# A change to a kernel

A Trainium2 kernel in raw Bass. Each change is traced through the code before it is run; then its result is given, and at the end why.

## The inputs

From the reference program:

~~~python
kernel_name = 'mk_macaron_d1_jaxref_r8_663ae5'
_drawn_inputs = setup_inputs
def setup_inputs(seed: int=0):
    np.random.seed(seed)
    _w = jnp.asarray
    def _L0_attn_setup():
        import jax, jax.numpy as jnp
        import numpy as np
        import math
        DIM_EMB = 128
        DIM_QK = 128
        DIM_V = 128
        NORM_FACT = 1.0 / math.sqrt(DIM_EMB)
        key = jax.random.key(seed)
        k0, k1, k2, k3 = jax.random.split(key, 4)
        x = jax.random.normal(k0, (4, 512, DIM_EMB), dtype=jnp.float32)
        s = 1.0 / math.sqrt(DIM_EMB)
        Wq = jax.random.uniform(k1, (DIM_QK, DIM_EMB), jnp.float32, -s, s)
        Wk = jax.random.uniform(k2, (DIM_QK, DIM_EMB), jnp.float32, -s, s)
        Wv = jax.random.uniform(k3, (DIM_V, DIM_EMB), jnp.float32, -s, s)
        return {'x': x, 'Wq': Wq, 'Wk': Wk, 'Wv': Wv}
    _L0_attn_in = _L0_attn_setup()
    def _L0_ffn_setup():
        import jax, jax.numpy as jnp
        import numpy as np
        TOP_K = 8
        key = jax.random.key(seed)
        ks = jax.random.split(key, 6)
        B, S, D, F, E = (2, 128, 128, 64, 64)
        x = jax.random.normal(ks[0], (B, S, D), dtype=jnp.float32)
        centroids = jax.random.normal(ks[1], (E, D), dtype=jnp.float32) * 0.05
        expert_biases = jnp.zeros((E,), dtype=jnp.float32)
        Ws_up = jax.random.normal(ks[2], (D, F), dtype=jnp.float32) / np.sqrt(D)
        Ws_down = jax.random.normal(ks[3], (F, D), dtype=jnp.float32) / np.sqrt(F)
        W_up = jax.random.normal(ks[4], (E, D, F), dtype=jnp.float32) / np.sqrt(D)
        W_down = jax.random.normal(ks[5], (E, F, D), dtype=jnp.float32) / np.sqrt(F)
        return {'x': x, 'centroids': centroids, 'expert_biases': expert_biases, 'Ws_up': Ws_up, 'Ws_down': Ws_down, 'W_up': W_up, 'W_down': W_down}
    _L0_ffn_in = _L0_ffn_setup()
    _d = {'L0_attn_x': _L0_attn_in['x'], 'L0_attn_Wq': _L0_attn_in['Wq'], 'L0_attn_Wk': _L0_attn_in['Wk'], 'L0_attn_Wv': _L0_attn_in['Wv'], 'L0_ffn_centroids': _L0_ffn_in['centroids'], 'L0_ffn_expert_biases': _L0_ffn_in['expert_biases'], 'L0_ffn_Ws_up': _L0_ffn_in['Ws_up'], 'L0_ffn_Ws_down': _L0_ffn_in['Ws_down'], 'L0_ffn_W_up': _L0_ffn_in['W_up'], 'L0_ffn_W_down': _L0_ffn_in['W_down']}
    _x0 = _d['L0_attn_x']
    _d['L0_attn_x'] = jax.random.normal(jax.random.fold_in(jax.random.key(seed), 1), (1, 2048, 128), dtype=_x0.dtype)
    del _x0
    return _d
def setup_inputs(seed=0):
    import zlib
    import numpy as np
    out = dict(_drawn_inputs(seed))
    spreads = {'L0_ffn_expert_biases': (0.0, 0.1)}
    factors = {}
    for name, (base, spread) in spreads.items():
        noise = np.random.default_rng([zlib.crc32(name.encode()), seed]).standard_normal(out[name].shape)
        drawn = base * np.exp(spread * noise) if base else spread * noise
        out[name] = jnp.asarray(drawn.astype(out[name].dtype))
    for name, factor in factors.items():
        out[name] = (out[name] * factor).astype(out[name].dtype)
    return out
~~~

## The kernel

This version passes the check below. Parts that the changes do not touch are left out, as marked.

~~~python
from contextlib import ExitStack
import concourse.bass as bass
from concourse import mybir
F32 = mybir.dt.float32
F32R = mybir.dt.float32r
ALU = mybir.AluOpType
ACT = mybir.ActivationFunctionType
AX = mybir.AxisListType.X
P = 128
CH = 512
TPC = CH // P
EPS = 1e-5
TOP = 8
LAG = 3
# ... lines 15 to 21 stand in the diff
    T, D = x_d.shape
    E = cent_d.shape[1]
    F = wsup_d.shape[1]
    assert D == P and 2 * F == P and 2 * E == P and T % CH == 0
    NT = T // P
    NCH = T // CH
    PAIRS = E // 2
    UNITS = PAIRS + 1
    NQ = NT // GT
    GW = GT * P
    KB = T // CH
    NORM = 1.0 / float(D) ** 0.5
    NR = 4
    WP = 8
    PW = E * F // WP
    SP = 4
    x_v = x_d.rearrange("(t p) d -> p t d", p=P)
    out_v = out_d.rearrange("(t p) d -> p t d", p=P)
    with ExitStack() as ctx:
        def sb(name, shape, dt=F32, stack=ctx):
            return stack.enter_context(nc.sbuf_tensor(name, shape, dt))
        def sem(name):
            return ctx.enter_context(nc.semaphore(name))
        x = sb("x", [P, NT, D])
        ident = sb("ident", [P, P])
        spread = sb("spread", [P, E], F32R)
        wup = [sb("wup_hi", [P, E * F], F32R), sb("wup_lo", [P, E * F], F32R)]
        wdn = [sb("wdn_hi", [P, PAIRS, D], F32R), sb("wdn_lo", [P, PAIRS, D], F32R)]
        early = ctx.enter_context(ExitStack())
        xnT_b = [sb("xnT_hi_b", [P, 2, CH], F32R, early)]
        xn_b, cwT_b1 = sb("xn_b", [P, TPC, D], F32, early), sb("cwT_b1", [P, CH], F32R, early)
        xnT_b.append(sb("xnT_lo_b", [P, 2, CH], F32R, early))
        biased_b, aff_b = sb("biased_b", [P, TPC, E], F32, early), sb("aff_b", [P, TPC, E], F32, early)
# ... lines 55 to 57 left out
        v = [sb("v_hi", [P, NT, D], F32R), sb("v_lo", [P, NT, D], F32R)]
        SM = E + F + 3 * D
        small = [sb("small_hi", [P, SM], F32R), sb("small_lo", [P, SM], F32R)]
        wsdn = [sb("wsdn_hi", [F, D], F32R), sb("wsdn_lo", [F, D], F32R)]
        bias = sb("bias", [P, E])
        mhalf = sb("mhalf", [P, TPC])
        cen = [s[:, 0:E] for s in small]
        wsup = [s[:, E:E + F] for s in small]
        wq, wk, wv = ([s[:, E + F + i * D:E + F + (i + 1) * D] for s in small] for i in range(3))
        cwT_0 = sb("cwT_0", [P, CH], F32R)
        stat = sb("stat", [P, 2, TPC, 6])
        mv = sb("mv", [P, 2, TPC, 2])
        rs = sb("rs", [P, 2, 4, TPC])
        rec = sb("rec", [P, TPC, E])
        sil = sb("sil", [P, TPC, E])
        rest = sb("rest", [P, TPC, E])
        top = sb("top", [P, TPC, TOP])
        wsum = sb("wsum", [P, 2, TPC])
        cw2 = sb("cw2", [P, TPC, 2 * E])
        ffn = ctx.enter_context(ExitStack())
        xnT_a = [sb("xnT_hi_a", [P, 2, CH], F32R, ffn), sb("xnT_lo_a", [P, 2, CH], F32R, ffn)]
        xn_a, cwT_a1 = sb("xn_a", [P, TPC, D], F32, ffn), sb("cwT_a1", [P, CH], F32R, ffn)
        biased_a, aff_a = sb("biased_a", [P, TPC, E], F32, ffn), sb("aff_a", [P, TPC, E], F32, ffn)
        silu = sb("silu", [P, NS, CH], F32, ffn)
        sel = sb("sel", [P, E, F], F32R, ffn)
        gated = sb("gated", [P, NG, CH], F32, ffn)
        with ExitStack() as first:
            raws = sb("raws", [P, SM], F32, first)
            rawd = sb("rawd", [F, D], F32, first)
        gpart = [sb("gpart_hi", [P, NGP, CH], F32R, ffn), sb("gpart_lo", [P, NGP, CH], F32R, ffn)]
        with ExitStack() as first:
            raw = sb("raw", [P, NR, PW], F32, first)
        x2T = [sb("x2T_hi", [P, CH], F32R, ffn), sb("x2T_lo", [P, CH], F32R, ffn)]
        yT = sb("yT", [P, CH], F32, ffn)
        xn2 = sb("xn2", [P, TPC, D], F32, ffn)
        ffn.close()
        xnT, xn, cwT = [xnT_a, xnT_b], [xn_a, xn_b], [[cwT_0, cwT_a1], [cwT_0, cwT_b1]]
        biased, aff = [biased_a, biased_b], [aff_a, aff_b]
        pT = [sb("pT_hi", [P, 2, NT, GW], F32R), sb("pT_lo", [P, 2, NT, GW], F32R)]
# ... lines 97 to 99 left out
        psums = sb("psums", [P, NT, KB])
        pinv = sb("pinv", [P, 2, GT, 2])
        oT = sb("oT", [P, GW])
        bank = [ctx.enter_context(nc.psum_tensor(f"bank{i}", [P, CH], F32)) for i in range(4)]
        lrow = ctx.enter_context(nc.psum_tensor("lrow", [P, 4 * CH], F32))
        hid = [lrow[:, 0:CH], lrow[:, CH:2 * CH]]
        gate = [lrow[:, 2 * CH:3 * CH], lrow[:, 3 * CH:4 * CH]]
        yacc = [bank[0], bank[1]]
        mp, mq = bank[2], bank[3]
        tb, ob = [bank[2], bank[3]], [bank[0], bank[1]]
        s_x = [sem(f"x_in{c}") for c in range(NCH)]
        s_small, s_bias = sem("small_in"), sem("bias_in")
        s_raw = [sem(f"raw_in{i}") for i in range(NR)]
        s_out = sem("out_stored")
        s_pool = sem("pool_step")
        s_id, s_spread = sem("ident_made"), sem("spread_made")
        s_wh, s_wl = sem("small_hi_made"), sem("small_lo_made")
        s_whi = sem("weight_piece_hi")
        s_w = sem("weight_piece_split")
        s_sel = sem("sel_piece_made")
        s_hid, s_gate = sem("hidden_ready"), sem("gate_ready")
        s_silu, s_gated = sem("silu_done"), sem("gated_done")
        s_ghi, s_glo, s_glop = sem("gated_hi_done"), sem("gated_lo_done_dve"), sem("gated_lo_done_pool")
# ... lines 123 to 137 stand in the diff
        def wait_low(eng, U):
            pool = on_pool(U % UNITS)
            eng.wait_ge(s_glop if pool else s_glo, lows(U, pool))
        def flat(t):
            return t[:, :, :].rearrange("p t d -> p (t d)")
        def low_part(eng, U):
            m = P if U % UNITS else F
            eng.wait_ge(s_ghi, U + 1)
            return eng.tensor_tensor(gpart[1][0:m, U % NGP, :], gated[0:m, U % NG, :],
                                     gpart[0][0:m, U % NGP, :].bitcast(F32), ALU.subtract)
# ... lines 148 to 152 left out
        def _(sp):
            for c in range(NCH):
                sp.dma_start(x[:, c * TPC:(c + 1) * TPC, :], x_v[:, c * TPC:(c + 1) * TPC, :]).then_inc(s_x[c], 16)
                if c == 0:
                    for src, lo, n in ((cent_d, 0, E), (wsup_d, E, F), (wq_d, E + F, D),
                                       (wk_d, E + F + D, D), (wv_d, E + F + 2 * D, D)):
                        sp.dma_start(raws[:, lo:lo + n], src).then_inc(s_small, 16)
                    sp.dma_start(rawd[:, :], wsdn_d).then_inc(s_small, 16)
                    sp.dma_start(bias[:, :], bias_d.partition_broadcast(P)).then_inc(s_bias, 16)
# ... lines 162 to 166 left out
            for c in range(NCH):
                sp.wait_ge(e_x, NCH + c + 1)
                sp.dma_start(out_v[:, c * TPC:(c + 1) * TPC, :], x[:, c * TPC:(c + 1) * TPC, :]).then_inc(s_out, 16)
            sp.wait_ge(s_out, 16 * NCH)
        @block.gpsimd
        def _(pool):
            steps = [0]
            def link(ins):
                steps[0] += 1
                ins.then_inc(s_pool, 1)
                pool.wait_ge(s_pool, steps[0])
            def rstd(k, n, stats, done):
                pool.wait_ge(stats, n + 1)
                ve, y, t, r = (rs[:, k, i, :] for i in range(4))
                link(nc.gpsimd.tensor_scalar(ve, mv[:, k, :, 1], EPS, None, ALU.add))
                link(nc.gpsimd.tensor_tensor(y, ve, mhalf[:, :], ALU.pow))
                link(nc.gpsimd.tensor_tensor(t, y, y, ALU.mult))
                link(nc.gpsimd.tensor_tensor(t, t, ve, ALU.mult))
                link(nc.gpsimd.tensor_scalar(t, t, -0.5, 1.5, ALU.mult, ALU.add))
                nc.gpsimd.tensor_tensor(r, y, t, ALU.mult).then_inc(done, 1)
            def piece_lo(k):
                pool.wait_ge(s_whi, k + 1)
                nc.gpsimd.tensor_tensor(piece(k, 1), raw[:, k % NR, :], piece(k, 0).bitcast(F32), ALU.subtract).then_inc(s_w, 1)
            def weights(n):
                pool.wait_ge(p_sil, n + 1)
                pool.wait_ge(p_top, n + 1)
                link(nc.gpsimd.tensor_tensor(rec[:, :, :], rec[:, :, :], sil[:, :, :], ALU.mult))
                nc.gpsimd.tensor_tensor(rec[:, :, :], rec[:, :, :], rest[:, :, :], ALU.mult).then_inc(p_w, 1)
            def normed_weights(n):
                pool.wait_ge(p_inv, n + 1)
                inv = wsum[:, 1, :].unsqueeze(2).to_broadcast([P, TPC, E])
                link(nc.gpsimd.tensor_tensor(cw2[:, :, 0:E].bitcast(F32R), rec[:, :, :], inv, ALU.mult))
                link(nc.gpsimd.tensor_tensor(rec[:, :, :], rec[:, :, :], inv, ALU.mult))
                nc.gpsimd.tensor_tensor(cw2[:, :, E:2 * E], rec[:, :, :], cw2[:, :, 0:E], ALU.subtract).then_inc(p_cw, 1)
            link(nc.gpsimd.memset(ident[:, :], 0.0))
            nc.gpsimd.affine_select(out=ident[:, :], in_=ident[:, :], compare_op=ALU.not_equal, fill=1.0,
                                    base=0, pattern=[[-1, P]], channel_multiplier=1).then_inc(s_id, 1)
            link(nc.gpsimd.memset(mhalf[:, :], -0.5))
            for f in range(2):
                for c in range(NCH):
                    n = f * NCH + c
                    if c == 0:
                        rstd(0, n, p_st, p_rs)
                        if f == 0:
                            for k in range(NR):
                                piece_lo(k)
                        weights(n)
                        normed_weights(n)
                    for u in range(UNITS):
                        if on_pool(u):
                            low_part(nc.gpsimd, n * UNITS + u).then_inc(s_glop, 1)
# ... lines 218 to 230 stand in the diff
        @block.scalar
        def _(act):
            def silu_unit(u, n):
                U = n * UNITS + u
                m = P if u else F
                act.wait_ge(s_hid, U + 1)
                if U >= NS:
                    act.wait_ge(s_gated, U - NS + 1)
                nc.scalar.activation(silu[0:m, U % NS, :], hid[U % 2][0:m, :], ACT.Silu).then_inc(s_silu, 1)
            def hi_unit(u, n):
                U = n * UNITS + u
                m = P if u else F
# ... lines 243 to 245 left out
                nc.scalar.copy(gpart[0][0:m, U % NGP, :], gated[0:m, U % NG, :]).then_inc(s_ghi, 1)
            def pro_hi(n):
                act.wait_ge(p_xT, n + 1)
                nc.scalar.copy(xnT[n // NCH][0][:, n % 2, :], mp[:, :]).then_inc(p_hi, 1)
            def pro_sil(n):
                act.wait_ge(p_affs, n + 1)
                nc.scalar.activation(sil[:, :, :], aff[n // NCH][:, :, :], ACT.Silu).then_inc(p_sil, 1)
            def pro_cwT(n):
                act.wait_ge(p_cwT, n + 1)
                nc.scalar.copy(cwT[n // NCH][n % 2][:, :], mp[:, :]).then_inc(p_cwr, 1)
            def epi_y(n):
                act.wait_ge(s_down, (n + 1) * UNITS)
                if n:
                    act.wait_ge(e_yT, n)
                nc.scalar.mul(yT[:, :], yacc[n % 2][:, :], 0.5).then_inc(e_y, 1)
            def epi_hi(c):
                act.wait_ge(e_xT, c + 1)
                nc.scalar.copy(x2T[0][:, :], mq[:, :]).then_inc(e_hi, 1)
            def epi_proj_hi(c, k):
# ... lines 265 to 284 stand in the diff
                for c in range(NCH):
                    n = f * NCH + c
                    if c == 0:
# ... lines 288 to 297 stand in the diff
                            piece_hi(NR + u // 2)
# ... lines 299 to 317 stand in the diff
                        if f == 0:
                            epi_hi(c)
                            for k in range(3):
                                epi_proj_hi(c, k)
                if f == 0:
                    def exp_bank(t, j):
                        if j == 0:
                            act.wait_ge(a_mx, t + 1)
                        if t:
                            act.wait_ge(a_t, KB * (t - 1) + j + 1)
                        nc.scalar.activation(prow[:, j * CH:(j + 1) * CH], lrow[:, j * CH:(j + 1) * CH], ACT.Exp,
                                             bias=nmax[:, t % 2:t % 2 + 1], accum_out=psums[:, t, j:j + 1]).then_inc(a_exp, 1)
                    def turn_hi(t, q):
# ... lines 331 to 333 left out
                        nc.scalar.copy(pT[0][:, t // GT % 2, 4 * q:4 * q + 4, t % GT * P:(t % GT + 1) * P],
                                       tb[q % 2][:, :].rearrange("p (k n) -> p k n", n=P)).then_inc(a_thi, 1)
                    def o_copy(g):
# ... lines 337 to 339 left out
                        nc.scalar.copy(oT[:, :], ob[g % 2][:, 0:GW]).then_inc(a_oc, 1)
                    for t in range(NT):
                        if t == T_XT:
                            pro_hi(NCH)
                        exp_bank(t, 0)
                        exp_bank(t, 1)
                        turn_hi(t, 0)
                        exp_bank(t, 2)
                        turn_hi(t, 1)
                        exp_bank(t, 3)
                        turn_hi(t, 2)
# ... lines 351 to 358 stand in the diff
            def link(ins):
                steps[0] += 1
                ins.then_inc(s_dve, 1)
                dve.wait_ge(s_dve, steps[0])
            def gate_unit(u, n):
                U = n * UNITS + u
                dve.wait_ge(s_silu, U + 1)
                if U >= NG:
                    dve.wait_ge(s_ghi, U - NG + 1)
                    wait_low(dve, U - NG)
                if u == 0:
                    nc.vector.tensor_copy(gated[0:F, U % NG, :], silu[0:F, U % NS, :]).then_inc(s_gated, 1)
                    return
                R = n * PAIRS + u - 1
                dve.wait_ge(s_gate, R + 1)
                nc.vector.tensor_tensor(gated[:, U % NG, :], silu[:, U % NS, :], gate[R % 2], ALU.mult).then_inc(s_gated, 1)
# ... lines 375 to 419 stand in the diff
                link(nc.vector.tensor_scalar(wsum[:, 0, :], wsum[:, 0, :], 1e-8, None, ALU.add))
                nc.vector.reciprocal(wsum[:, 1, :], wsum[:, 0, :]).then_inc(p_inv, 1)
            def epi_x(n, c):
                dve.wait_ge(e_yT, n + 1)
                nc.vector.tensor_tensor(x[:, c * TPC:(c + 1) * TPC, :], x[:, c * TPC:(c + 1) * TPC, :],
                                        mq[:, :].rearrange("p (t d) -> p t d", d=D), ALU.add).then_inc(e_x, 1)
            def epi_lo(c):
                dve.wait_ge(e_hi, c + 1)
                nc.vector.tensor_tensor(x2T[1][:, :], mq[:, :], x2T[0][:, :].bitcast(F32), ALU.subtract).then_inc(e_lo, 1)
            def epi_proj_lo(c, k):
# ... lines 430 to 436 stand in the diff
            dve.wait_ge(s_x[0], 16)
            stats(0, 0, p_st)
            dve.wait_ge(s_id, 1)
            nc.vector.tensor_tensor(spread[:, :], ident[:, 0:E], ident[:, E:2 * E], ALU.add).then_inc(s_spread, 1)
            dve.wait_ge(s_wh, 2)
            nc.vector.tensor_tensor(small[1][:, :], raws[:, :], small[0][:, :].bitcast(F32), ALU.subtract).then_inc(s_wl, 1)
            nc.vector.tensor_tensor(wsdn[1][:, :], rawd[:, :], wsdn[0][:, :].bitcast(F32), ALU.subtract).then_inc(s_wl, 1)
            dve.wait_ge(s_bias, 16)
            for f in range(2):
                for c in range(NCH):
                    n = f * NCH + c
                    if c == 0:
# ... lines 449 to 475 stand in the diff
                                epi_x(n - 1, c - 1)
# ... lines 477 to 488 stand in the diff
                        if f == 0:
                            epi_stats(c)
                            normed(1, c, c, xn2, e_rs, e_xn)
                            epi_lo(c)
                            for k in range(3):
                                epi_proj_lo(c, k)
                if f == 0:
                    def turn_lo(t, q):
                        dve.wait_ge(a_thi, 4 * t + q + 1)
                        at = (slice(None), t // GT % 2, slice(4 * q, 4 * q + 4), slice(t % GT * P, (t % GT + 1) * P))
                        nc.vector.tensor_tensor(pT[1][at], tb[q % 2][:, :].rearrange("p (k n) -> p k n", n=P),
                                                pT[0][at].bitcast(F32), ALU.subtract).then_inc(a_tlo, 1)
                    def max_bank(t, j):
                        dve.wait_ge(a_l, KB * t + j + 1)
                        return nc.vector.reduce_max(pmax[:, j:j + 1], lrow[:, j * CH:(j + 1) * CH], AX)
# ... lines 504 to 507 left out
                    def inverse(g):
                        link(nc.vector.tensor_reduce(pinv[:, g % 2, :, 0], psums[:, GT * g:GT * (g + 1), :], AX, ALU.add))
                        link(nc.vector.reciprocal(pinv[:, g % 2, :, 1], pinv[:, g % 2, :, 0]))
                        link(nc.vector.tensor_scalar(pinv[:, g % 2, :, 0], pinv[:, g % 2, :, 1], NORM, None, ALU.mult))
                    def add_o(g):
                        dve.wait_ge(a_oT, g + 1)
                        inverse(g)
                        for i in range(GT):
                            ins = nc.vector.scalar_tensor_tensor(
                                out=x[:, GT * g + i, :], in0=ob[g % 2][:, GW + i * P:GW + (i + 1) * P],
                                scalar=pinv[:, g % 2, i, 0:1], in1=x[:, GT * g + i, :], op0=ALU.mult, op1=ALU.add)
                        ins.then_inc(a_x, 1)
                    for t in range(NT):
                        if t == T_XT:
                            normed(0, NCH, 0, xn[1], p_rs, p_xn)
                        for j in range(KB):
                            if t:
                                turn_lo(t - 1, j)
                            ins = max_bank(t, j)
                        link(ins)
                        row_max(t)
                        if t % GT == 1 and t // GT >= 2:
                            add_o(t // GT - 2)
                        if t == T_XT - 1:
                            stats(0, 0, p_st)
# ... lines 533 to 542 stand in the diff
        @block.tensor
        def _(pe):
            def product(out, a, b):
                nc.tensor.matmul(out, a[0], b[1], start=True, stop=False)
                nc.tensor.matmul(out, a[1], b[0], start=False, stop=False)
                return nc.tensor.matmul(out, a[0], b[0], start=False, stop=True)
            def up(u, n):
                U = n * UNITS + u
                if n == 0 and u and (u - 1) % (PAIRS // WP) == 0:
# ... lines 552 to 555 left out
                product(hid[U % 2][0:P if u else F, :], w, [a[:, n % 2, :] for a in xnT[n // NCH]]).then_inc(s_hid, 1)
                if u:
# ... lines 558 to 560 left out
                    if n % NCH == 0 and (u - 1) % (PAIRS // SP) == 0:
                        pe.wait_ge(s_sel, n // NCH * SP + (u - 1) // (PAIRS // SP) + 1)
                    one = sel[:, 2 * u - 2:2 * u, :].rearrange("p e f -> p (e f)")
                    nc.tensor.matmul(gate[R % 2], one, cwT[n // NCH][n % 2][:, :], start=True, stop=True).then_inc(s_gate, 1)
            def down(u, n):
                U = n * UNITS + u
                m = P if u else F
# ... lines 568 to 578 left out
            def turn(src, ps, done):
                for i in range(TPC):
                    ins = nc.tensor.transpose(ps[:, i * P:(i + 1) * P], src[:, i * P:(i + 1) * P], ident[:, :])
                ins.then_inc(done, 1)
            def pro_xT(n):
                pe.wait_ge(p_xn, n + 1)
                if n:
                    pe.wait_ge(p_cwr, n)
                turn(flat(xn[n // NCH]), mp, p_xT)
            def pro_aff(n):
                pe.wait_ge(p_lo, n + 1)
                for i in range(TPC):
                    ins = product(mp[:, i * E:(i + 1) * E], [a[:, n % 2, i * P:(i + 1) * P] for a in xnT[n // NCH]], cen)
                ins.then_inc(p_aff, 1)
            def pro_cw(n):
                pe.wait_ge(p_cw, n + 1)
                turn(flat(cw2), mp, p_cwT)
            def epi_yT(n):
                pe.wait_ge(e_y, n + 1)
                if 0 < n <= NCH:
                    pe.wait_ge(e_prlo, 3 * n)
                elif n:
                    pe.wait_ge(e_x, n)
                turn(yT, mq, e_yT)
            def epi_xT(c):
                pe.wait_ge(e_xn, c + 1)
                turn(flat(xn2), mq, e_xT)
# ... lines 606 to 618 stand in the diff
                for c in range(NCH):
                    n = f * NCH + c
                    if n == 0:
# ... lines 622 to 628 stand in the diff
                        up(u, n)
                        if u >= LAG:
                            down(u - LAG, n)
# ... lines 632 to 651 stand in the diff
                        epi_yT(n)
                        if f == 0:
                            epi_xT(c)
                            for k in range(3):
                                epi_proj(c, k)
                if f == 0:
                    def logits(t, j):
                        if t:
                            pe.wait_ge(a_exp, KB * (t - 1) + j + 1)
                        product(lrow[:, j * CH:(j + 1) * CH], [a[:, t * P:(t + 1) * P] for a in qT],
                                [a[:, j * CH:(j + 1) * CH] for a in kT]).then_inc(a_l, 1)
                    def turn_p(t, q):
                        pe.wait_ge(a_exp, KB * t + q + 1)
                        if 4 * t + q >= 2:
                            pe.wait_ge(a_tlo, 4 * t + q - 1)
# ... lines 667 to 673 stand in the diff
                            if k == 0 and g >= 2:
                                pe.wait_ge(a_x, g - 1)
                            if k % 4 == 0:
                                pe.wait_ge(a_tlo, 4 * (GT * g + GT - 1) + k // 4 + 1)
                            p = [a[:, g % 2, k, :] for a in pT]
                            o = ob[g % 2][:, 0:GW]
                            nc.tensor.matmul(o, v[0][:, k, :], p[1], start=(k == 0), stop=False)
                            nc.tensor.matmul(o, v[1][:, k, :], p[0], start=False, stop=False)
                            ins = nc.tensor.matmul(o, v[0][:, k, :], p[0], start=False, stop=(k == NT - 1))
                            if k == NT - 1:
                                ins.then_inc(a_o, 1)
                    def turn_o(g):
                        pe.wait_ge(a_oc, g + 1)
                        for i in range(GT):
                            ins = nc.tensor.transpose(ob[g % 2][:, GW + i * P:GW + (i + 1) * P],
                                                      oT[:, i * P:(i + 1) * P], ident[:, :])
                        ins.then_inc(a_oT, 1)
                    pe.wait_ge(e_prlo, 3 * NCH)
                    half = NT // GT
                    for t in range(NT):
                        g = t // GT
                        at = t % GT * half
                        for j, n_k in enumerate(SHARE):
# ... lines 697 to 699 left out
                            if j == KB - 1:
                                if t % GT == 1 and g >= 2:
                                    turn_o(g - 2)
                                if t == T_XT:
                                    pe.wait_ge(a_tlo, 4 * (t - 1) + 3)
                                    pro_xT(NCH)
                                if t == T_AFF:
                                    pe.wait_ge(a_tlo, 4 * (t - 1) + 3)
                                    pro_aff(NCH)
                            if g:
                                weigh(g - 1, range(at, at + n_k))
# ... lines 711 to 720 stand in the diff
    import concourse.bacc as bacc
    from concourse.bass_utils import run_bass_kernel_spmd as run
    x = np.asarray(L0_attn_x)
    b, s, d = x.shape
    w_up, w_down = np.asarray(L0_ffn_W_up), np.asarray(L0_ffn_W_down)
    e, _, f = w_up.shape
    arrays = {
        "x": x.reshape(b * s, d),
        "w_up": w_up.transpose(1, 0, 2).reshape(d, e * f),
# ... lines 730 to 734 left out
        "wq": np.asarray(L0_attn_Wq).T,
        "wk": np.asarray(L0_attn_Wk).T,
        "wv": np.asarray(L0_attn_Wv).T,
# ... lines 738 to 745 left out
~~~

## The check

Each version is built for the chip and then run in the instruction-level simulator with its race detector on. The run must end, and the outputs must be finite and agree with the reference within bounds. A version can fail by a data race, a semaphore race, a deadlock, NaN or inf, wrong values, a read of memory that it has not written, or a refusal by the build. The simulator fills memory that was never written with NaN and refuses most reads of bytes that still belong to an earlier tile. The race detector takes semaphore waits and drains, with what follows from them, as order. Queue order serves between TensorE's matmuls and transposes, except in the row-tile case below; on another engine it does not order a compute instruction's write after an earlier compute instruction's read, whatever the distance. It also counts as data races, when nothing orders them, two engines on one PSUM bank and 32-partition quadrant, reads included; two matmuls from different row tiles of one tiling mode into one bank and quadrant; and two Pool instructions in which different Q7 cores both read or both write the same 16 partitions, the cores being counted from each operand's start partition. A wait on an engine's compute instruction covers its earlier compute instructions. Most reads of SBUF or PSUM bytes last written under another tensor's name are refused, padding included.

## Change 1, to the kernel above

~~~diff
--- before.py
+++ after.py
@@ -15,7 +15,7 @@
 NS, NG, NGP = 3, 3, 4
 GT = 2
 T_XT, T_AFF = 13, 14
-SHARE = (0, 1, 2, 5)
+SHARE = (0, 1, 1, 6)
 LOWEST = -3.4e38
 TINY = 1e-15
 def macaron_kernel(nc, x_d, wup_d, wdn_d, wsup_d, wsdn_d, cent_d, bias_d, wq_d, wk_d, wv_d, out_d):
@@ -123,15 +123,17 @@
         s_down = sem("down_done")
         s_dve = sem("dve_step")
         p_st, p_rs, p_xn, p_xT, p_hi, p_lo = (sem("p_" + n) for n in ("stats", "rstd", "xn", "xT", "hi", "lo"))
-        p_aff, p_affs, p_sil, p_top, p_w, p_inv, p_cw, p_cwT, p_cwr = (
-            sem("p_" + n) for n in ("aff", "aff_read", "sil", "top", "w", "inv", "cw", "cwT", "cwT_read"))
+        p_aff, p_affs, p_bias, p_max, p_sil, p_top, p_w, p_inv, p_cw, p_cwT, p_cwr = (
+            sem("p_" + n) for n in ("aff", "aff_read", "biased", "max", "sil", "top", "w", "inv", "cw", "cwT", "cwT_read"))
         e_y, e_yT, e_x, e_st, e_rs, e_xn, e_xT, e_hi, e_lo = (
             sem("e_" + n) for n in ("y", "yT", "x", "stats", "rstd", "xn", "xT", "hi", "lo"))
         e_pr, e_prhi, e_prlo = sem("e_proj"), sem("e_proj_hi"), sem("e_proj_lo")
         a_l, a_mx, a_exp, a_t, a_thi, a_tlo = (sem("a_" + n) for n in ("logits", "max", "exp", "pT", "pT_hi", "pT_lo"))
         a_o, a_oc, a_oT, a_x = (sem("a_" + n) for n in ("o", "o_copied", "oT", "x"))
+        def proj_bank(c, k):
+            return lrow[:, k * CH:(k + 1) * CH] if c == NCH - 1 else mq[:, :]
         def on_pool(u):
-            return u % 3 == 2
+            return u % 2 == 1
         def lows(U, pool):
             units = [u for u in range(UNITS) if on_pool(u) == pool]
             return U // UNITS * len(units) + sum(u <= U % UNITS for u in units)
@@ -218,13 +220,13 @@
                         if n == 0 and u % 2 == 0 and NR + u // 2 < 2 * WP:
                             piece_lo(NR + u // 2)
                         if c + 1 < NCH:
-                            if u == 3:
+                            if u == 4:
                                 rstd(0, n + 1, p_st, p_rs)
-                            if u == 20:
+                            if u == 22:
                                 weights(n + 1)
-                            if u == 23:
+                            if u == 25:
                                 normed_weights(n + 1)
-                        if f == 0 and c and u == 12:
+                        if f == 0 and c and u == 14:
                             rstd(1, c - 1, e_st, e_rs)
                 if f == 0:
                     rstd(1, NCH - 1, e_st, e_rs)
@@ -265,20 +267,20 @@
                 act.wait_ge(e_pr, 3 * c + k + 1)
                 dst = (qT[0][:, c * CH:(c + 1) * CH], kT[0][:, c * CH:(c + 1) * CH],
                        v[0][:, c * TPC:(c + 1) * TPC, :].rearrange("p t d -> p (t d)"))[k]
-                nc.scalar.copy(dst, mq[:, :]).then_inc(e_prhi, 1)
+                nc.scalar.copy(dst, proj_bank(c, k)).then_inc(e_prhi, 1)
             def piece_hi(k):
                 act.wait_ge(s_raw[k % NR], 16 * (k // NR + 1))
                 nc.scalar.copy(piece(k, 0), raw[:, k % NR, :]).then_inc(s_whi, 1)
-            def make_sel():
-                for k in range(SP):
-                    at = slice(k * E // SP, (k + 1) * E // SP)
-                    nc.scalar.copy(sel[:, at, :], spread[:, at].bitcast(F32).unsqueeze(2)
-                                   .to_broadcast([P, E // SP, F])).then_inc(s_sel, 1)
+            def make_sel(k):
+                at = slice(k * E // SP, (k + 1) * E // SP)
+                nc.scalar.copy(sel[:, at, :], spread[:, at].bitcast(F32).unsqueeze(2)
+                               .to_broadcast([P, E // SP, F])).then_inc(s_sel, 1)
             act.wait_ge(s_small, 16 * 6)
             nc.scalar.copy(small[0][:, :], raws[:, :]).then_inc(s_wh, 1)
             nc.scalar.copy(wsdn[0][:, :], rawd[:, :]).then_inc(s_wh, 1)
             act.wait_ge(s_spread, 1)
-            make_sel()
+            for k in range(SP):
+                make_sel(k)
             for k in range(NR):
                 piece_hi(k)
             for f in range(2):
@@ -288,10 +290,7 @@
                         if f == 0:
                             pro_hi(n)
                             pro_sil(n)
-                        else:
-                            pro_sil(n)
-                            make_sel()
-                        pro_cwT(n)
+                            pro_cwT(n)
                     for u in range(UNITS):
                         silu_unit(u, n)
                         if n == 0 and u % 2 == 0 and NR + u // 2 < 2 * WP:
@@ -299,19 +298,19 @@
                         if u or c:
                             hi_unit(*((u - 1, n) if u else (UNITS - 1, n - 1)))
                         if c + 1 < NCH:
-                            if u == 8:
+                            if u == 12:
                                 pro_hi(n + 1)
-                            if u == 13:
+                            if u == 18:
                                 pro_sil(n + 1)
-                            if u == 27:
+                            if u == 31:
                                 pro_cwT(n + 1)
                         if c:
                             if u == 5:
                                 epi_y(n - 1)
-                            if f == 0 and u == 18:
+                            if f == 0 and u == 19:
                                 epi_hi(c - 1)
-                            if f == 0 and u in (21, 24, 28):
-                                epi_proj_hi(c - 1, (21, 24, 28).index(u))
+                            if f == 0 and u in (23, 26, 29):
+                                epi_proj_hi(c - 1, (23, 26, 29).index(u))
                     if c == NCH - 1:
                         hi_unit(UNITS - 1, n)
                         epi_y(n)
@@ -351,8 +350,13 @@
                         turn_hi(t, 3)
                         if t % GT == 0 and t // GT >= 2:
                             o_copy(t // GT - 2)
+                    pro_sil(NCH)
                     o_copy(NQ - 2)
+                    make_sel(0)
+                    pro_cwT(NCH)
                     o_copy(NQ - 1)
+                    for k in range(1, SP):
+                        make_sel(k)
         @block.vector
         def _(dve):
             steps = [0]
@@ -375,45 +379,54 @@
             def lo_unit(u, n):
                 if not on_pool(u):
                     low_part(nc.vector, n * UNITS + u).then_inc(s_glo, 1)
-            def stats(k, c, done):
-                for i in range(TPC):
+            def raw_stats(k, c, tiles):
+                for i in tiles:
                     ins = nc.vector.bn_stats(stat[:, k, i, :], x[:, c * TPC + i, :])
-                link(ins)
+                return ins
+            def stats(k, c, done, tiles=range(TPC)):
+                link(raw_stats(k, c, tiles))
                 for i in range(TPC):
                     ins = nc.vector.bn_aggr(mv[:, k, i, :], stat[:, k, i, :])
                 ins.then_inc(done, 1)
-            def normed(k, n, c, dst, ready, done):
+            def normed(k, n, c, dst, ready, done, tiles=range(TPC)):
                 dve.wait_ge(ready, n + 1)
-                for i in range(TPC):
+                for i in tiles:
                     ins = nc.vector.tensor_scalar(dst[:, i, :], x[:, c * TPC + i, :], mv[:, k, i, 0:1],
                                                   rs[:, k, 3, i:i + 1], ALU.subtract, ALU.mult)
-                ins.then_inc(done, 1)
+                if TPC - 1 in tiles:
+                    ins.then_inc(done, 1)
             def pro_lo(n):
                 dve.wait_ge(p_hi, n + 1)
                 hi, lo = (a[:, n % 2, :] for a in xnT[n // NCH])
                 nc.vector.tensor_tensor(lo, mp[:, :], hi.bitcast(F32), ALU.subtract).then_inc(p_lo, 1)
             def bc(ap):
                 return ap.unsqueeze(1).to_broadcast([P, TPC, E])
-            def pro_aff(n):
-                dve.wait_ge(p_aff, n + 1)
+            def pro_aff(n, step):
+                f = n // NCH
                 ps = mp[:, 0:TPC * E].rearrange("p (t e) -> p t e", e=E)
-                f = n // NCH
-                nc.vector.tensor_tensor(biased[f][:, :, :], ps, bc(bias[:, :]), ALU.add)
-                link(nc.vector.tensor_copy(rest[:, :, :], ps))
-                link(nc.vector.tensor_tensor(rec[:, :, :], rest[:, :, :], ps, ALU.mult))
-                link(nc.vector.tensor_scalar(rec[:, :, :], rec[:, :, :], TINY * TINY, 2 * TINY, ALU.is_lt, ALU.mult))
-                nc.vector.tensor_tensor(aff[f][:, :, :], rec[:, :, :], ps, ALU.add).then_inc(p_affs, 1)
-            def pro_top(n):
+                if step == 0:
+                    dve.wait_ge(p_aff, n + 1)
+                    link(nc.vector.tensor_copy(rest[:, :, :], ps))
+                    link(nc.vector.tensor_tensor(rec[:, :, :], rest[:, :, :], ps, ALU.mult))
+                else:
+                    link(nc.vector.tensor_scalar(rec[:, :, :], rec[:, :, :], TINY * TINY, 2 * TINY, ALU.is_lt, ALU.mult))
+                    nc.vector.tensor_tensor(aff[f][:, :, :], rec[:, :, :], ps, ALU.add).then_inc(p_affs, 1)
+                    nc.vector.tensor_tensor(biased[f][:, :, :], ps, bc(bias[:, :]), ALU.add).then_inc(p_bias, 1)
+            def pro_top(n, step):
                 b = biased[n // NCH]
-                for i in range(TPC):
-                    ins = nc.vector.max(top[:, i, :], b[:, i, :])
-                link(ins)
-                for i in range(TPC):
-                    ins = nc.vector.match_replace(rest[:, i, :], top[:, i, :], b[:, i, :], LOWEST)
-                link(ins)
-                dve.wait_ge(p_affs, n + 1)
-                nc.vector.reciprocal(rec[:, :, :], aff[n // NCH][:, :, :])
-                nc.vector.tensor_tensor(rest[:, :, :], rest[:, :, :], b[:, :, :], ALU.not_equal).then_inc(p_top, 1)
+                if step == 0:
+                    dve.wait_ge(p_bias, n + 1)
+                    for i in range(TPC):
+                        ins = nc.vector.max(top[:, i, :], b[:, i, :])
+                    ins.then_inc(p_max, 1)
+                if step == 1:
+                    dve.wait_ge(p_max, n + 1)
+                    for i in range(TPC):
+                        ins = nc.vector.match_replace(rest[:, i, :], top[:, i, :], b[:, i, :], LOWEST)
+                    link(ins)
+                    nc.vector.tensor_tensor(rest[:, :, :], rest[:, :, :], b[:, :, :], ALU.not_equal)
+                if step == 2:
+                    nc.vector.reciprocal(rec[:, :, :], aff[n // NCH][:, :, :]).then_inc(p_top, 1)
             def pro_sum(n):
                 dve.wait_ge(p_w, n + 1)
                 link(nc.vector.tensor_reduce(wsum[:, 0, :], rec[:, :, :], AX, ALU.add))
@@ -430,7 +443,7 @@
                 dve.wait_ge(e_prhi, 3 * c + k + 1)
                 dst = [(qT[h][:, c * CH:(c + 1) * CH], kT[h][:, c * CH:(c + 1) * CH],
                         v[h][:, c * TPC:(c + 1) * TPC, :].rearrange("p t d -> p (t d)"))[k] for h in range(2)]
-                nc.vector.tensor_tensor(dst[1], mq[:, :], dst[0].bitcast(F32), ALU.subtract).then_inc(e_prlo, 1)
+                nc.vector.tensor_tensor(dst[1], proj_bank(c, k), dst[0].bitcast(F32), ALU.subtract).then_inc(e_prlo, 1)
             def epi_stats(c):
                 dve.wait_ge(e_x, c + 1)
                 stats(1, c, e_st)
@@ -449,27 +462,39 @@
                         if f == 0:
                             normed(0, n, 0, xn[f], p_rs, p_xn)
                             pro_lo(n)
-                            pro_aff(n)
-                            pro_top(n)
-                        pro_sum(n)
+                            pro_aff(n, 0)
+                            pro_aff(n, 1)
+                            for step in range(3):
+                                pro_top(n, step)
+                            pro_sum(n)
                     for u in range(UNITS):
                         gate_unit(u, n)
                         if u or c:
                             lo_unit(*((u - 1, n) if u else (UNITS - 1, n - 1)))
                         if c + 1 < NCH:
-                            if u == 1:
+                            if u == 0:
                                 if f == 0:
                                     dve.wait_ge(s_x[c + 1], 16)
-                                stats(0, c + 1, p_st)
-                            if u == 5:
-                                normed(0, n + 1, c + 1, xn[f], p_rs, p_xn)
+                                raw_stats(0, c + 1, (0, 1))
+                            if u == 2:
+                                stats(0, c + 1, p_st, (2, 3))
+                            if u == 6:
+                                normed(0, n + 1, c + 1, xn[f], p_rs, p_xn, (0, 1))
                             if u == 8:
+                                normed(0, n + 1, c + 1, xn[f], p_rs, p_xn, (2, 3))
+                            if u == 12:
                                 pro_lo(n + 1)
-                            if u == 12:
-                                pro_aff(n + 1)
                             if u == 15:
-                                pro_top(n + 1)
+                                pro_aff(n + 1, 0)
+                            if u == 16:
+                                pro_aff(n + 1, 1)
+                            if u == 18:
+                                pro_top(n + 1, 0)
+                            if u == 20:
+                                pro_top(n + 1, 1)
                             if u == 22:
+                                pro_top(n + 1, 2)
+                            if u == 24:
                                 pro_sum(n + 1)
                         if c:
                             if u == 9:
@@ -477,12 +502,14 @@
                             if f == 0:
                                 if u == 10:
                                     epi_stats(c - 1)
-                                if u == 14:
-                                    normed(1, c - 1, c - 1, xn2, e_rs, e_xn)
-                                if u == 18:
+                                if u == 16:
+                                    normed(1, c - 1, c - 1, xn2, e_rs, e_xn, (0, 1))
+                                if u == 17:
+                                    normed(1, c - 1, c - 1, xn2, e_rs, e_xn, (2, 3))
+                                if u == 19:
                                     epi_lo(c - 1)
-                                if u in (21, 24, 28):
-                                    epi_proj_lo(c - 1, (21, 24, 28).index(u))
+                                if u in (23, 26, 29):
+                                    epi_proj_lo(c - 1, (23, 26, 29).index(u))
                     if c == NCH - 1:
                         lo_unit(UNITS - 1, n)
                         epi_x(n, c)
@@ -533,10 +560,14 @@
                         if t == T_XT:
                             pro_lo(NCH)
                         if t == T_AFF:
-                            pro_aff(NCH)
-                    pro_top(NCH)
+                            pro_aff(NCH, 0)
+                            pro_aff(NCH, 1)
+                            pro_top(NCH, 0)
+                    pro_top(NCH, 1)
+                    pro_top(NCH, 2)
                     for j in range(KB):
                         turn_lo(NT - 1, j)
+                    pro_sum(NCH)
                     add_o(NQ - 2)
                     add_o(NQ - 1)
                     dve.wait_ge(a_x, NQ)
@@ -606,13 +637,14 @@
             def epi_proj(c, k):
                 if k == 0:
                     pe.wait_ge(e_lo, c + 1)
-                else:
+                elif c < NCH - 1:
                     pe.wait_ge(e_prlo, 3 * c + k)
+                out = proj_bank(c, k)
                 if k < 2:
-                    ins = product(mq[:, :], (wq, wk)[k], [a[:, :] for a in x2T])
+                    ins = product(out, (wq, wk)[k], [a[:, :] for a in x2T])
                 else:
                     for i in range(TPC):
-                        ins = product(mq[:, i * D:(i + 1) * D], [a[:, i * P:(i + 1) * P] for a in x2T], wv)
+                        ins = product(out[:, i * D:(i + 1) * D], [a[:, i * P:(i + 1) * P] for a in x2T], wv)
                 ins.then_inc(e_pr, 1)
             pe.wait_ge(s_id, 1)
             for f in range(2):
@@ -622,7 +654,6 @@
                         pro_xT(n)
                         pe.wait_ge(s_wl, 2)
                         pro_aff(n)
-                    if c == 0:
                         pro_cw(n)
                     pe.wait_ge(p_cwr, n + 1)
                     for u in range(UNITS):
@@ -632,20 +663,20 @@
                         elif c:
                             down(UNITS - LAG + u, n - 1)
                         if c + 1 < NCH:
-                            if u == 7:
+                            if u == 11:
                                 pro_xT(n + 1)
-                            if u == 11:
+                            if u == 14:
                                 pro_aff(n + 1)
-                            if u == 26:
+                            if u == 30:
                                 pro_cw(n + 1)
                         if c:
                             if u == 8:
                                 epi_yT(n - 1)
                             if f == 0:
-                                if u == 17:
+                                if u == 18:
                                     epi_xT(c - 1)
-                                if u in (20, 23, 27):
-                                    epi_proj(c - 1, (20, 23, 27).index(u))
+                                if u in (22, 25, 28):
+                                    epi_proj(c - 1, (22, 25, 28).index(u))
                     if c == NCH - 1:
                         for u in range(UNITS - LAG, UNITS):
                             down(u, n)
@@ -667,7 +698,7 @@
                         if q == 0 and t == T_XT:
                             pe.wait_ge(p_lo, NCH + 1)
                         if q == 0 and t == T_AFF:
-                            pe.wait_ge(p_affs, NCH + 1)
+                            pe.wait_ge(p_bias, NCH + 1)
                         turn(prow[:, q * CH:(q + 1) * CH], tb[q % 2], a_t)
                     def weigh(g, ks):
                         for k in ks:
@@ -711,10 +742,10 @@
                                 at += n_k
                     for j in range(KB):
                         turn_p(NT - 1, j)
+                    weigh(NQ - 1, range(NT))
                     turn_o(NQ - 2)
-                    weigh(NQ - 1, range(NT))
+                    pro_cw(NCH)
                     turn_o(NQ - 1)
-                    pe.wait_ge(a_tlo, 4 * NT)
 def kernel(L0_attn_x, L0_attn_Wq, L0_attn_Wk, L0_attn_Wv, L0_ffn_centroids, L0_ffn_expert_biases,
            L0_ffn_Ws_up, L0_ffn_Ws_down, L0_ffn_W_up, L0_ffn_W_down):
     import numpy as np
~~~

### Trace

1. Hunks in order.
 - `SHARE` becomes (0,1,1,6).
 - New semaphores `p_bias` and `p_max`. `proj_bank` moves the last chunk's projections from `mq` to `lrow` banks 0 to 2. `on_pool` becomes odd units.
 - Pool: slots u=4, 22, 25, 14.
 - ACT: `epi_proj_hi` reads `proj_bank`, `make_sel` takes one quarter `k`, slots move. `pro_sil(NCH)`, `make_sel(0)` and `pro_cwT(NCH)` move among the last `o_copy` calls, and quarters 1 to 3 follow.
 - DVE: stats, normed, aff and top are split into steps. `pro_sum(NCH)` moves before `add_o(NQ - 2)`.
 - PE: slots move, `turn_p` waits for `p_bias`, and the tail order becomes weigh(7), turn_o(6), pro_cw(4), turn_o(7). The last `a_tlo` wait is removed.

2. Constants: T=2048, so NT=16, NCH=4, GT=2, NQ=8, KB=4, GW=256. UNITS=33. `SHARE` sums to 8 and `half` is 8, so weigh(g-1) gets 8 tiles at each t and 16 over two. weigh(6) ends at t=15.

3. Does the Pool/DVE split still count correctly? `lows` derives its count from `on_pool`: odd u gives 16 Pool units and 17 DVE units. Pool and DVE both iterate by the same predicate, and `wait_low` picks the matching semaphore. Unit 0 stays on DVE with m=F. The counts agree.

4. The router steps. In `pro_aff`, step 0 copies to `rest` (linked) and forms `rec` (linked). Step 1 links the threshold, then writes `aff` (`p_affs`) and `biased` (`p_bias`). `pro_top` step 0 waits for `p_bias`, which covers the earlier `aff` write too. Step 1 waits for `p_max`, then a link sits between `match_replace` and `not_equal`. Step 2's `reciprocal` rewrites `rec`, whose last reader, the `aff` add, is covered by `p_bias`. `not_equal` carries no increment, but `p_top` sits on a later DVE instruction, and that wait covers it. Closed by `.then_inc(p_top, 1)`.

5. Could `rec` or `rest` for n+1 overrun Pool's use for n? DVE waits for `p_aff` n+2, which follows `p_lo`, `p_hi`, `p_xT` and PE's `pe.wait_ge(p_cwr, n)` in `pro_xT`. That needs `p_cwT`, hence `p_cw`. Pool has finished.

6. Stats in two parts: `raw_stats` for tiles (0,1) has no link, while the link after (2,3) waits on a later DVE instruction and covers both before `bn_aggr`. `normed` increments only when tile 3 is in the part, once per n, and both halves sit behind the `ready` wait. Sound.

7. `proj_bank` at c=3: epi_proj(3,0..2) writes lrow banks 0, 1, 2, that is hid[0], hid[1], gate[0]. Their last readers are silu and the gate multiplication of n=3. `e_y` for n=3 needs `s_down` at 4*33, whose inputs come after all of those reads, and `e_lo` follows. Between k values no bank is shared, so dropping the `e_prlo` wait is harmless there. Logits begin after `pe.wait_ge(e_prlo, 3 * NCH)`, 12. Closed.

8. Is there a cycle at the attention tail? DVE: pro_top(4,1), pro_top(4,2), turn_lo(15,0..3), pro_sum(4) waiting for `p_w`=5. Pool needs `p_sil`=5, from ACT `pro_sil(NCH)` after its t loop, which only needs `p_affs`=5 from t=14. PE: weigh(7) at k=0 needs `a_x`>=6, which add_o(5) gives at t=15; k=12 needs `a_tlo` 64, which comes before `pro_sum`. turn_o(6) needs `a_oc`=7. pro_cw(4) needs `p_cw`=5, from Pool after `p_inv`. ACT pro_cwT(4) then gets `p_cwT`=5. Everything can progress.

9. `pro_cw(NCH)` writes `mp`, which is tb[0]. Its last readers are turn_hi and turn_lo of (15,2). PE has already waited for `a_tlo`>=64 inside weigh(7), so no bank conflict. The removed final `a_tlo` wait has this substitute.

10. Now `make_sel(0)`, which runs before `o_copy(NQ - 1)`. `sel` was allocated on `ffn`, and `ffn.close()` precedes `pT = [sb("pT_hi", ...), ...]`, so these share bytes. Offsets per partition from the ffn base: xnT hi and lo 0 to 8192; xn_a to 10240; cwT_a1 to 12288; biased_a and aff_a to 14336; silu 3*2048 to 20480; sel 20480 to 36864. `pT_hi` is [2,16,256] fp32, 32768 bytes: slot 0 is 0 to 16384 and slot 1 is 16384 to 32768. `pT_lo` follows from 32768.

11. Quarter 0 of `sel` is experts 0 to 15, 16*64*4 = 4096 bytes: 20480 to 24576. In `pT_hi` slot 1 that is offset 4096 to 8192, and each k row is 1024 bytes, so k = 4 to 7. weigh(7) uses `a[:, g % 2, k, :]` with g%2=1, so these are exactly live inputs of the last group.

12. What orders weigh(7) before that write? ACT ahead of `make_sel(0)`: turn_hi(15,0..3), pro_sil(4) (`p_affs`), o_copy(6). The waits of `o_copy` are left out; what its copy needs is group 6's result, `a_o`=7, which weigh(6) gives at t=15, before weigh(7) has started. The next PE increment that proves weigh(7) finished is `a_o`=8, or `p_cwT`=5 after it, and ACT meets those only in `pro_cwT(NCH)` and `o_copy(NQ - 1)`, both after `make_sel(0)`. A wait of o_copy(6) for `a_oc`'s consumer turn_o(6) is impossible, since turn_o(6) itself waits for that copy.

13. Other readers of the same bytes: turn_lo(15,1) on DVE reads `pT[0]` slot 1, k 4 to 7, odd-tile columns, signalled by `a_tlo`=62. ACT turn_hi(15,3) depends on PE turn_p(15,3), which waits for `a_tlo` at 4*15+3-1 = 62, so this reader is ordered. weigh(7) is not: PE issues it only after turn_p(15,3), while ACT copies (15,3) and goes on.

14. Timing may make the overlap real. After turn_hi(15,3) ACT has two instructions and then the `sel` write, while PE has twelve matmuls for k 0 to 3 before it reads k=4. If the write goes first, weigh(7) also reads bytes last written as `sel`. Would an allocator filling downward rescue it? Mirrored, `sel` quarter 0 lands in the end of `pT_lo` slot 1, again live.

15. Quarters 1 to 3 come after `pro_cwT(NCH)` and `o_copy(NQ - 1)`, both past weigh(7), so only quarter 0 is exposed. `cwT[1][0]` is `cwT_0`, outside the ffn stack, so `pro_cwT(NCH)` itself overlays nothing.

16. Weighing: the semaphore reordering holds and no deadlock appears. The fault is ACT's write of `sel[:, 0:16, :]` over `pT_hi` slot 1, k 4 to 7, with no wait after weigh(7)'s matmuls. The pair is unordered on every schedule; a refused stale read, or wrong values, would only follow from one timing. The forecast is a data race, with a foreign-tensor read as the runner-up.

Verdict before the run: it fails with a data race (chance of passing: 6 in 100).

### Result

The version failed with a data race.

~~~text
RaceCondition: Single-core race (core 0)
WRITE(sel) without proper synchronization with prior op READ(pT_hi) which is PE instruction #1931, but this WRITE is only synchronized with PE instructions through #1916.
Prior Instruction I-7706 :  PE Matmult out=[dt.float32@bank1_set:[[512, 128], [1, 256]]] in=[dt.float32r@pT_hi_set+5120:[[8192, 128], [1, 256]], dt.float32r@v_hi_set+512:[[2048, 128], [1, 128]]] start_tensor_calc=False stop_tensor_calc=False tile_size=(128, 128) tile_position=(0, 0) 
Current Instruction I-1821 : ACT TensorCopy out=[dt.float32r@sel_set:[[4096, 128], [1, 1024]]] in=[dt.float32@spread_set:[[64, 128], [1, 16], [0, 64]]]  update:S[sel_piece_made]++1
~~~

## Trying a fix

Step 12 found it. PE #1931 is weigh(7)'s third matmul at k=4: `pT_hi` element offset 5120 is 4096 for slot 1 plus 4·256. Counting back three per k, #1916 is turn_p(15,3)'s last transpose, all that `make_sel(0)` has behind it. The write needs a wait behind weigh(7); `pro_cwT(NCH)` has one.

~~~diff
--- before.py
+++ after.py
@@ -353,6 +353,6 @@
                     pro_sil(NCH)
                     o_copy(NQ - 2)
+                    pro_cwT(NCH)
                     make_sel(0)
-                    pro_cwT(NCH)
                     o_copy(NQ - 1)
                     for k in range(1, SP):
~~~

`pro_cwT(NCH)` waits for `p_cwT`, which PE raises after weigh(7), so every matmul reading the overlaid rows is covered; weigh(7)'s own `a_tlo` wait for 64 brings in the DVE readers. No count changes, and `pro_cw(NCH)` never needs `s_sel`, so no cycle appears. Quarter 0 still precedes `o_copy(NQ - 1)`. What remains is a second fault hidden behind the first, in the moved router slots or in left-out waits. Chance of passing: 87 in 100.

The patched version passed the check.

The run confirms that `make_sel(0)` behind `pro_cwT(NCH)` satisfies the check, and no second fault showed; the patched version was not run on a chip. It cures the fault and changes only the order of two lines. It gives up the overlap of quarter 0's write with `weigh(NQ - 1, range(NT))`. Joining quarter 0 to the loop after `o_copy(NQ - 1)` should serve too, since it would still stand behind the wait in `pro_cwT(NCH)`; that order was not run.

## Why change 1 failed

The deciding rule is from the check, with the overlap from the code: a write needs a wait behind an earlier read on another engine, even when the two go by different tensor names on the same bytes.

Before the change, all of `make_sel()` ran after `o_copy(NQ - 1)`, whose left-out waits likely cover group 7's result.

A chip could be harmed too: the Trainium skill's architecture overview says engines are independent and unsynchronised concurrent access to the same memory is a real hazard. No run shows wrong output.

The trace in hindsight. Steps 10 to 12 decided it, and their numbers hold when recounted. The message settles the overlap and the missing order, and with them the allocator doubt in step 14: quarter 0 met `pT_hi`, as for upward filling. Step 12 rested on the left-out waits of `o_copy`, and said so; the message bears it out. Step 14's timing was not shown by a run. The patched version supports the closings in steps 3 to 9, whose lines it keeps, and step 15, since quarter 0 now stands behind the same `pro_cwT(NCH)` as the other quarters.

To carry over. When a write into a buffer that shares bytes with another tensor is moved earlier, compute the offsets down to the slot and row, and require that waits or drains, direct or through other engines, order it after every earlier read and write of those bytes, those on its own engine included where queue order does not serve.
